# A change to a kernel

A Trainium2 kernel in raw Bass. Each change is traced through the code before it is run; then its result is given, and at the end why.

## The inputs

From the reference program:

~~~python
kernel_name = 'mk_adaln_d2_jaxref_r8_9ef1ff'
~~~

The reference program's inputs, by name, type and shape:

~~~text
L0_attn_x: float32 [2, 1024, 128]
L0_attn_Wq: float32 [128, 128]
L0_attn_bq: float32 [128]
L0_attn_Wl: float32 [128, 32]
L0_attn_bl: float32 [32]
L0_attn_Wk: float32 [32, 128]
L0_attn_bk: float32 [128]
L0_attn_Wv: float32 [32, 128]
L0_attn_bv: float32 [128]
L0_attn_Wo: float32 [128, 128]
L0_attn_bo: float32 [128]
L0_ffn_router_w: float32 [8, 128]
L0_ffn_w1_w: float32 [8, 512, 128]
L0_ffn_w1_b: float32 [8, 512]
L0_ffn_w2_w: float32 [8, 128, 512]
L0_ffn_w2_b: float32 [8, 128]
L0_ffn_wg_w: float32 [8, 512, 128]
L0_ffn_wg_b: float32 [8, 512]
L0_c: float32 [2, 128]
L0_wmod: float32 [128, 768]
L1_attn_Wq: float32 [128, 128]
L1_attn_bq: float32 [128]
L1_attn_Wk: float32 [128, 128]
L1_attn_bk: float32 [128]
L1_attn_Wv: float32 [128, 128]
L1_attn_bv: float32 [128]
L1_attn_Wo: float32 [128, 128]
L1_attn_bo: float32 [128]
L1_ffn_shared_w1: float32 [512, 128]
L1_ffn_shared_w2: float32 [128, 512]
L1_ffn_experts_w1: float32 [8, 512, 128]
L1_ffn_experts_w2: float32 [8, 128, 512]
L1_ffn_gate_w: float32 [8, 128]
L1_c: float32 [2, 128]
L1_wmod: float32 [128, 768]
~~~

## The kernel

This version passes the check below. Parts that the changes do not touch are left out, as marked.

~~~python
from contextlib import ExitStack
import numpy as np
import concourse.bass as bass
from concourse import mybir
F32 = mybir.dt.float32
BF16 = mybir.dt.bfloat16
I32 = mybir.dt.int32
ALU = mybir.AluOpType
ACT = mybir.ActivationFunctionType
AX = mybir.AxisListType
P = 128
B, S = 2, 1024
T = B * S
NT = T // P
BT = S // P
HEADS, DH = 16, 8
HG = 4
GB = HEADS // HG
NG = B * GB
LAT = 32
E, FF = 8, 512
FC = FF // P
HALF = 512
NH = T // HALF
PIECES = 3
KR = PIECES * PIECES * DH
KM = KR + PIECES
KD = PIECES * DH
KX = (2 * PIECES - 1) * DH
SCALE = float(DH) ** -0.5
EPS_LN = 1e-5
EPS_NORM = 1e-6
BIG = 1e30
TOP = 2
MT = (TOP * T + E * (P - 1)) // P
RING = 3
AHEAD = 6
ROUND = 12
SAFE_SCORE = 60.0
C_ID, C_BLOCK, C_SEL, C_IOTA = 0, 128, 256, 384
C_HEAD = C_IOTA + NT * E
C_TRI = C_HEAD + HEADS
C_ONES = C_TRI + P
C_ROW = C_ONES + P
C_STEP = C_ROW + P
C_BEFORE = C_STEP + NT
C_PAIR = C_BEFORE + E * E
C_SPARE = C_PAIR + 2 * NT
C_PART = C_SPARE + MT
C_END = C_PART + 1
(V_BQ0, V_BK0, V_BL0, V_BQ1, V_CT) = (0, 1, 2, 3, 4)
V_EPS = V_CT + 2 * B
V_END = V_EPS + 1
R_BV0, R_BKV1, R_BO1 = 0, 128, 384
R_END = 512
(A_WQ0, A_WL0, A_RT0, A_WQ1, A_WKV1, A_WO1, A_RT1) = (0, 128, 160, 168, 296, 552, 680)
A_END = 688
W1_W = 2 * FF
def build(nc, x_in, consts_in, vecs_in, rows_in, attnw_in, lowrank_in, wo0_in, wmod_in, w2b_in, hb_in, up0_in,
          down0_in, shared1_in, exp1_in, out):
    q_scr = nc.dram_tensor("q_pieces", [NG, KD + PIECES, HG * S], BF16, kind="Internal").ap()
    k_scr = nc.dram_tensor("k_pieces", [NG, KX + PIECES, HG * S], BF16, kind="Internal").ap()
    hb_scr = nc.dram_tensor("hidden_bias_pieces", [PIECES, E * 2 * FF], BF16, kind="Internal").ap()
    h_scr = nc.dram_tensor("mixture_in", [T, P], F32, kind="Internal").ap()
    y_scr = [nc.dram_tensor(f"mixture_out{l}", [TOP * T + MT * P, P], F32, kind="Internal").ap() for l in range(2)]
    with ExitStack() as ctx:
        def sb(name, shape, dt=F32):
            return ctx.enter_context(nc.sbuf_tensor(name, shape, dt))
        def ps(name, shape):
            return ctx.enter_context(nc.psum_tensor(name, shape, F32))
        def sem(name):
            return ctx.enter_context(nc.semaphore(name))
        SAB = [ps("bank01", [P, 2 * HALF]), ps("bank23", [P, 2 * HALF])]
        B4, B5, B6, B7 = (ps(f"bank{i}", [P, HALF]) for i in (4, 5, 6, 7))
        consts = sb("consts", [P, C_END])
        ident = consts[:, C_ID:C_ID + P]
        block_mask = consts[:, C_BLOCK:C_BLOCK + P]
        den_sel = consts[:, C_SEL:C_SEL + P]
        iota = consts[:, C_IOTA:C_HEAD].rearrange("p (t e) -> p t e", e=E)
        vecs = sb("vecs", [P, V_END])
        rows = sb("rows", [P, R_END])
        attnw = sb("attnw", [P, A_END])
        lowrank = sb("lowrank", [LAT, 2 * P])
        wo0 = sb("wo0", [P, GB, P])
        wo0g = sb("wo0g", [P, B, GB, P])
        wo1g = sb("wo1g", [P, B, P])
        bo1g = sb("bo1g", [P, B, P])
        w2b = sb("w2b", [E, P])
        ones3 = sb("ones3", [PIECES, P], BF16)[:, :]
        silu_c = sb("silu_c", [P, 2 * B])
        modc = sb("modc", [P, 2, 6, B])
        gmod = sb("gmod", [P, 2, 4, B, P])
        norms = sb("norms", [HEADS, B, 2, 2])
        norm_s = sb("norm_s", [HEADS, 4])
        worst = sb("worst", [1, 2])
        need_max = sb("need_max", [1, 1], mybir.dt.int32)
        X = sb("X", [P, NT, P])
        hT = sb("hT", [P, T])
        XN = sb("XN", [P, B, BT, P])
        GT = sb("GT", [P, E, NT])
        stats = sb("stats", [P, BT, 6])
        mv = sb("mv", [P, BT, 2])
        sd = sb("sd", [P, BT])
        rstd = sb("rstd", [P, BT])
        latT = sb("latT", [LAT, S])
        R5 = sb("R5", [P, E * FF])
        V_all = R5[:, 0:NG * BT * HG * DH].rearrange("p (g i h d) -> p g i h d", g=NG, i=BT, h=HG)
        Vg = R5[:, E * FF // 2:E * FF].rearrange("p (n i h d) -> p n i h d", n=2, i=BT, h=HG)
        W0dn = R5[:, :].rearrange("p (e w) -> p e w", e=E)
        R3 = sb("R3", [P, E * 2 * FF])
        Kb = R3[:, 0:HG * S].bitcast(BF16).rearrange("p (n t) -> p n t", n=2)
        Qb = R3[:, HG * S:2 * HG * S].bitcast(BF16).rearrange("p (n t) -> p n t", n=2)
        W0up = R3[:, :].rearrange("p (e w) -> p e w", e=E)
        mx = sb("mx", [P, 2, HG * BT])
        mneg = sb("mneg", [HG * BT, P])
        m3 = sb("m3", [HG * BT, 2, PIECES, P], BF16)
        gate_w = sb("gate_w", [P, 12, NT, E])
        gate_s = sb("gate_s", [P, 10, NT])
        gsel = sb("gsel", [P, TOP, NT])
        seen = sb("seen", [P, NT + 1, E])
        exp_s = sb("exp_s", [P, 3, E])
        slot = sb("slot", [P, 4, TOP, NT])
        slot_i = sb("slot_i", [P, 3, TOP, NT], I32)
        dst = sb("dst", [P, 3, MT])
        dst_i = sb("dst_i", [P, MT], I32)
        tok_i = sb("tok_i", [P, MT], I32)
        tile_w = sb("tile_w", [1, MT, E])
        tile_e = sb("tile_e", [1, MT])
        tile_i = sb("tile_i", [1, MT], I32)
        Wsh = sb("Wsh", [P, W1_W])
        R1 = sb("R1", [P, 10240])
        ACC = R1[:, E * W1_W:E * W1_W + T].rearrange("p (i d) -> p i d", d=P)
        qk32 = R1[:, 0:4 * S].rearrange("p (b n t) -> p b n t", b=B, n=2)
        pieces = R1[:, 4 * S:10 * S].bitcast(BF16).rearrange("p (b n j t) -> p b n j t", b=B, n=2, j=PIECES)
        At = R1[:, 0:NG * S].rearrange("p (g t) -> p g t", g=NG)
        W1 = R1[:, 0:E * W1_W].rearrange("p (e w) -> p e w", e=E)
        R2 = sb("R2", [P, 8192])
        wmod = R2[:, 4096:4096 + 12 * P].rearrange("p (l w) -> p l w", l=2)
        silu_cb = R2[:, 4096 + 12 * P:4096 + (12 + 2 * B) * P].rearrange("p (n d) -> p n d", d=P)
        PR = R2[:, :].rearrange("p (n h t) -> p n h t", n=4, h=HG)
        BR = R2[0:PIECES, 0:E * FF].bitcast(BF16).rearrange("p (e w) -> p e w", e=E)
        H = R2[:, 0:2 * FC * HALF].rearrange("p (n f t) -> p n f t", n=2, f=FC)
        is_lane = R2[:, 4096:6144].bitcast(BF16).rearrange("p (n m) -> p n m", m=P)
        is_tile = R2[:, 6144:6144 + TOP * NT * MT // 2].bitcast(BF16).rearrange("p (n j) -> p n j", j=MT)
        in_tile = R2[:, 6144 + TOP * NT * MT // 2:6144 + 3 * TOP * NT * MT // 2].bitcast(BF16)\
            .rearrange("p (n w j) -> p n w j", w=2, j=MT)
        Yt = R2[:, 4096:8192].rearrange("p (c i d) -> p c i d", c=TOP, i=NT)
        KVW = 2 * P + 4
        attn1 = []
        for R in (R3, R2):
            ZQ, TQ, QF = (R[:, i * S:(i + 1) * S] for i in range(3))
            TK, KF = (R[:, i * S:(i + 1) * S].rearrange("p (i d) -> p i d", i=BT) for i in (3, 4))
            KVt = R[:, 5 * S:5 * S + BT * KVW].rearrange("p (i d) -> p i d", i=BT)
            KVB = R[:, 5 * S + BT * KVW:5 * S + BT * KVW + P + HEADS]
            NRM = R[:, 3 * S:3 * S + BT * HEADS].rearrange("p (i h) -> p i h", h=HEADS)
            attn1.append((ZQ, TQ, QF, TK, KF, KVt, KVB, NRM))
        gate_scratch = gate_w[:, :, :, :].rearrange("p n t e -> p (n t e)")
        gsign = gate_scratch[:, 0:2 * 2 * B * P]
        R4 = sb("R4", [P, 2560])
        hb32 = R4[0:E, 0:2 * FF]
        hb_pieces = R4[0:E, 2 * FF:5 * FF].bitcast(BF16).rearrange("p (j w) -> p j w", j=PIECES)
        PV_sb = R4[:, 0:2 * HALF].rearrange("p (n t) -> p n t", n=2)
        den_r = R4[:, 2 * HALF:3 * HALF]
        XgT = R4[:, 0:RING * P].rearrange("p (n d) -> p n d", n=RING)
        Yg = R4[:, RING * P:2 * RING * P].rearrange("p (n d) -> p n d", n=RING)
        act_out, hid, hidT = (R2[:, 4096 + 2 * i * FF:4096 + 2 * (i + 1) * FF].rearrange("p (n w) -> p n w", n=2) for i in range(3))
        Xg = R2[:, 4096 + 6 * FF:4096 + 6 * FF + AHEAD * P].rearrange("p (n d) -> p n d", n=AHEAD)
        lat = [latT[:, :], gate_scratch[0:LAT, 0:S]]
        gT = latT[0:E, :]
        SQ = R2[:, 6144:8192].rearrange("p (n t) -> p n t", n=2)
        zero_one = R2[:, 0:4096].bitcast(BF16).rearrange("p (n t) -> p n t", n=2)
        s_vecs, s_wm, s_small, s_wts = (sem(n) for n in ("vecs_loaded", "wmod_loaded", "small_loaded", "wts_loaded"))
        s_x = [sem(f"x_loaded_{b}") for b in range(B)]
        s_w0d, s_w0u, s_w1, s_br = (sem(n) for n in ("down0_loaded", "up0_loaded", "experts1_loaded", "bias_rows_loaded"))
        s_wo0 = sem("wo0_loaded")
        s_hb, s_hbs = sem("bias_pieces_ready"), sem("bias_pieces_stored")
        s_xm, s_hst = sem("mixture_in_ready"), sem("mixture_in_stored")
        s_wsh = sem("shared_loaded")
        s_dve, s_act, s_pool = sem("dve_chain"), sem("act_chain"), sem("pool_chain")
        s_silu, s_scb, s_modmm, s_mod = sem("silu_c_ready"), sem("silu_cb_ready"), sem("mod_products"), sem("mod_ready")
        s_rowmm, s_row, s_rows = sem("mod_row_products"), sem("mod_rows_evacuated"), sem("mod_rows_ready")
        s_var, s_sd, s_xn, s_tr, s_ht = (sem(n) for n in ("var_ready", "sd_ready", "xn_ready", "xn_turned", "ht_ready"))
        s_lat, s_latsb, s_qmm, s_kmm, s_vmm = (sem(n) for n in ("lat_mm", "lat_ready", "q_mm", "k_mm", "v_mm"))
        s_qk, s_v, s_pc = sem("qk_evacuated"), sem("v_ready"), sem("pieces_ready")
        s_sq, s_nb, s_nr, s_nt, s_ntr, s_flag = (sem(n) for n in (
            "squares_ready", "norms_summed", "norms_taken", "norm_bound", "norm_bound_turned", "need_max_ready"))
        s_zo, s_scr = sem("zero_one_ready"), [sem(f"pieces_stored_{b}") for b in range(B)]
        s_scr2 = [sem("max_rows_even_stored"), sem("max_rows_odd_stored")]
        s_kq = [sem("kq_even_loaded"), sem("kq_odd_loaded")]
        s_kqx = [sem("first_max_rows_even_loaded"), sem("first_max_rows_odd_loaded")]
        s_mm, s_mred, s_mtr, s_mev, s_m3, s_m3c = (sem(n) for n in ("max_scores", "max_taken", "max_turned", "max_evac", "max_split", "max_split_chain"))
        s_kqm = [sem("max_kq_even_loaded"), sem("max_kq_odd_loaded")]
        s_vz, s_vg, s_ones = sem("vg_padding_ready"), sem("vg_ready"), sem("ones_ready")
        s_st, s_ex, s_pv, s_pve, s_den, s_denr, s_at = (sem(n) for n in (
            "scores_ready", "probs_ready", "pv_done", "pv_evacuated", "den_spread", "den_recip", "attn_normed"))
        s_wog, s_wo = sem("wo_scaled"), sem("wo_done")
        s_res = [sem(f"mixture_added_{b}") for b in range(B)]
        s_lg, s_gx, s_ge, s_gate, s_gtr, s_gts, s_b2 = (sem(n) for n in (
            "logits_ready", "gate_exp_in", "gate_exp_out", "gates_ready", "gates_turned", "gates_t_ready", "bias2_ready"))
        s_acc0 = sem("acc_started")
        s_gm, s_y, s_o, s_ac = (sem(n) for n in ("shared_up", "shared_silu", "shared_down", "shared_taken"))
        s_ch, s_cnt, s_oh, s_im, s_idx = (sem(n) for n in (
            "choices_ready", "pairs_counted", "slot_tables_ready", "slots_inverted", "indices_ready"))
        def both(name):
            return [sem(f"{name}{l}") for l in range(2)]
        s_xg = [[sem(f"gathered{l}_{v}") for v in range(AHEAD)] for l in range(2)]
        s_sc = [[sem(f"scattered{l}_{v}") for v in range(RING)] for l in range(2)]
        s_xt, s_xte, s_g, s_u, s_ga, s_hh, s_hr, s_hre, s_dn, s_ys = (both(n) for n in (
            "tile_turned", "tile_t_ready", "tile_gate_mm", "tile_up_mm", "tile_act", "tile_hidden", "tile_hidden_turned",
            "tile_hidden_t", "tile_down_mm", "tile_out"))
        s_yt = [sem(f"mixture_out_loaded_{b}") for b in range(B)]
        s_q1, s_kv1, s_kvt, s_qe, s_ke, s_qf, s_kf, s_kvm, s_kvb, s_nn, s_ot, s_ott, s_oe = (sem(n) for n in (
            "q1_mm", "kv1_mm", "kv1_ready", "q_exp_ready", "k_exp_ready", "qf_ready", "kf_ready", "kv_sum", "kv_masked",
            "num_norm", "o_ready", "o_turned", "o_t_ready"))
        s_r1 = sem("block1_attention_added")
        s_out = sem("out_stored")
        SMALL = 4
        WTS = 2
        GI = GB
        ATT_UNITS = 2 * BT
        block = ctx.enter_context(nc.Block())
        @block.sync
        def _(sp):
            def load_x(b):
                sp.dma_start(X[:, b * BT:(b + 1) * BT, :], x_in[b].rearrange("(i p) d -> p i d", p=P)).then_inc(s_x[b], 16)
            sp.dma_start(vecs[:, :], vecs_in).then_inc(s_vecs, 16)
            load_x(0)
            sp.dma_start(wmod[:, :, :], wmod_in).then_inc(s_wm, 16)
            sp.dma_start(consts[:, :], consts_in).then_inc(s_small, 16)
            sp.dma_start(attnw[:, :], attnw_in).then_inc(s_wts, 16)
            load_x(1)
            sp.dma_start(lowrank[:, :], lowrank_in).then_inc(s_wts, 16)
            sp.dma_start(rows[:, :], rows_in).then_inc(s_small, 16)
            sp.dma_start(w2b[:, :], w2b_in).then_inc(s_small, 16)
            sp.dma_start(hb32, hb_in).then_inc(s_small, 16)
            sp.dma_start(wo0[:, :, :], wo0_in).then_inc(s_wo0, 16)
            sp.dma_start(Wsh[:, :], shared1_in).then_inc(s_wsh, 16)
            sp.wait_ge(s_zo, 2)
            sp.dma_start(q_scr[:, KD:KD + PIECES, :], zero_one[0:NG * PIECES, 0, :]).then_inc(s_scr[0], 16)
            sp.dma_start(k_scr[:, KX:KX + PIECES, :], zero_one[0:NG * PIECES, 1, :]).then_inc(s_scr[0], 16)
            def load_products(g, k, signal):
                for turn in range(PIECES):
                    at = slice(turn * KD, (turn + 1) * KD)
                    sp.dma_start(Kb[at, k, :], k_scr[g, turn * DH:turn * DH + KD, :].rearrange("g r t -> (g r) t"))\
                      .then_inc(signal, 16)
                    sp.dma_start(Qb[at, k, :], q_scr[g, 0:KD, :].rearrange("g r t -> (g r) t")).then_inc(signal, 16)
            def load_max_rows(g, k, signal):
                sp.dma_start(Kb[KR:KM, k, :], k_scr[g, KX:KX + PIECES, :].rearrange("g r t -> (g r) t")).then_inc(signal, 16)
                sp.dma_start(Qb[KR:KM, k, :], q_scr[g, KD:KD + PIECES, :].rearrange("g r t -> (g r) t")).then_inc(signal, 16)
            for b in range(B):
                for n, scr in enumerate((q_scr, k_scr)):
                    sp.wait_ge(s_pc, 2 * b + n + 1)
                    for at in range((PIECES, 2 * PIECES - 1)[n]):
                        sp.dma_start(scr[b * GB:(b + 1) * GB, at * DH:(at + 1) * DH, :]
                                     .rearrange("g d (h t) -> g (d h) t", h=HG),
                                     pieces[:, b, n, at % PIECES, :]).then_inc(s_scr[b], 16)
                sp.wait_ge(s_scr[b], 16 * (2 * (b == 0) + 3 * PIECES - 1))
                if b == 0:
                    for k in range(2):
                        load_products(slice(k, k + 1), k, s_kqm[k])
                        load_max_rows(slice(k, k + 1), k, s_kqx[k])
            sp.wait_ge(s_hb, 1)
            sp.dma_start(hb_scr.rearrange("j (e w) -> e j w", e=E), hb_pieces).then_inc(s_hbs, 16)
            for k in range(2):
                sp.wait_ge(s_kqm[k], 32 * PIECES)
                sp.wait_ge(s_kqx[k], 32)
            sp.wait_ge(s_flag, 1)
            flag = sp.value_load(need_max[0:1, 0:1], min_val=0, max_val=1)
            with sp.If(flag != 0):
                with sp.Fori(1, NG // 2) as i:
                    for k in range(2):
                        sp.wait_ge(s_mm, (i * 2 + (k - 1)) * (HG * BT))
                        load_products(bass.ds(i * 2 + k, 1), k, s_kqm[k])
                for k in range(2):
                    sp.wait_ge(s_scr2[k], 16 * (NG // 2 + 1))
                sp.wait_ge(s_mm, NG * HG * BT)
                for k in range(2):
                    load_products(slice(k, k + 1), k, s_kq[k])
                    load_max_rows(slice(k, k + 1), k, s_kq[k])
            with sp.If(flag == 0):
                for k in range(2):
                    sp.sem_inc(s_kq[k], 32 * (PIECES + 1))
            with sp.Fori(1, NG // 2) as i:
                for k in range(2):
                    sp.wait_ge(s_st, (i * 2 + (k - 1)) * (2 * ATT_UNITS))
                    load_products(bass.ds(i * 2 + k, 1), k, s_kq[k])
                    load_max_rows(bass.ds(i * 2 + k, 1), k, s_kq[k])
            sp.wait_ge(s_st, NG * 2 * ATT_UNITS)
            for e in range(0, E, 2):
                sp.dma_start(W0up[:, e:e + 2, :], up0_in[:, e:e + 2, :]).then_inc(s_w0u, 16)
            sp.wait_ge(s_pv, NG * ATT_UNITS + 4)
            sp.dma_start(W0dn, down0_in).then_inc(s_w0d, 16)
            sp.wait_ge(s_hbs, 16)
            sp.dma_start(BR, hb_scr.rearrange("j (e w) -> j e w", e=E)).then_inc(s_br, 16)
            def mixture_io(layer):
                for b in range(B):
                    sp.wait_ge(s_xm, layer * B + b + 1)
                    sp.dma_start(h_scr[b * S:(b + 1) * S, :].rearrange("(i p) d -> p i d", p=P),
                                 XN[:, b]).then_inc(s_hst, 16)
                if layer == 0:
                    sp.wait_ge(s_wo, B)
                    for e in range(0, E, 2):
                        sp.dma_start(W1[:, e:e + 2, :], exp1_in[:, e:e + 2, :]).then_inc(s_w1, 16)
                for v in range(RING):
                    sp.wait_ge(s_sc[layer][v], 16 * len(range(v, MT, RING)))
                for b in range(B):
                    for c in range(TOP):
                        sp.dma_start(Yt[:, c, b * BT:(b + 1) * BT, :],
                                     y_scr[layer][c * T + b * S:c * T + (b + 1) * S, :].rearrange("(i p) d -> p i d", p=P))\
                          .then_inc(s_yt[b], 16)
            mixture_io(0)
            mixture_io(1)
            for b in range(B):
                sp.wait_ge(s_res[b], 2)
                sp.dma_start(out[b].rearrange("(i p) d -> p i d", p=P), X[:, b * BT:(b + 1) * BT, :]).then_inc(s_out, 16)
            sp.wait_ge(s_out, 16 * B)
        def add_mixture(eng, link, layer, b):
            eng.wait_ge((s_acc0, s_ac)[layer], (B, NH)[layer])
            eng.wait_ge(s_yt[b], 16 * TOP * (layer + 1))
            a, x = ACC[:, b * BT:(b + 1) * BT, :], X[:, b * BT:(b + 1) * BT, :]
            for c in range(TOP):
                y = Yt[:, c, b * BT:(b + 1) * BT, :]
                link(eng.tensor_tensor(y, y, gsel[:, c, b * BT:(b + 1) * BT].unsqueeze(2).to_broadcast([P, BT, P]), ALU.mult))
                link(eng.tensor_tensor(a, a, y, ALU.add))
            link(eng.tensor_tensor(a, a, gmod[:, layer, 1, b, :].unsqueeze(1).to_broadcast([P, BT, P]), ALU.mult))
            eng.tensor_tensor(x, x, a, ALU.add).then_inc(s_res[b], 1)
        @block.gpsimd
        def _(pool):
            count = [0]
            def link(ins):
                count[0] += 1
                ins.then_inc(s_pool, 1)
                pool.wait_ge(s_pool, count[0])
            pool.memset(zero_one[0:NG * PIECES, 0, :], 0.0).then_inc(s_zo, 1)
            pool.memset(zero_one[0:NG * PIECES, 1, :], 1.0).then_inc(s_zo, 1)
            pool.memset(ones3, 1.0).then_inc(s_ones, 1)
            pool.memset(Vg[:, :, :, :, :], 0.0).then_inc(s_vz, 1)
            pool.wait_ge(s_vz, 1)
            pool.memset(Vg[:, :, :, :, DH:DH + 1], 1.0).then_inc(s_vz, 1)
            pool.wait_ge(s_vz, 2)
            pool.wait_ge(s_small, 16 * SMALL)
            for j in range(PIECES - 1):
                link(pool.tensor_copy(hb_pieces[:, j, :], hb32))
                link(pool.tensor_tensor(hb32, hb32, hb_pieces[:, j, :], ALU.subtract))
            pool.tensor_copy(hb_pieces[:, PIECES - 1, :], hb32).then_inc(s_hb, 1)
            pool.wait_ge(s_v, B * 2)
            pool.sem_inc(s_pv, 4)
            for k in range(2):
                pool.tensor_copy(Vg[:, k, :, :, 0:DH], V_all[:, k, :, :, :]).then_inc(s_vg, 1)
            with pool.Fori(1, NG // 2) as i:
                for k in range(2):
                    pool.wait_ge(s_pv, (i * 2 + (k - 1)) * ATT_UNITS + 4)
                    pool.tensor_copy(Vg[:, k, :, :, 0:DH],
                                     V_all[:, bass.ds(i * 2 + k, 1), :, :, :].rearrange("p g i h d -> p (g i) h d")).then_inc(s_vg, 1)
            for layer in range(2):
                def gather(j):
                    pool.indirect_dma_start(Xg[:, j % AHEAD, :], None, h_scr,
                                            bass.IndirectOffsetOnAxis(tok_i[:, j:j + 1], 0)).then_inc(s_xg[layer][j % AHEAD], 16)
                for b in range(B):
                    pool.wait_ge(s_tr, (2 * layer + 1) * B + b + 1)
                    scale, shift = (gmod[:, layer, kind, b, :].unsqueeze(1).to_broadcast([P, BT, P]) for kind in (2, 3))
                    link(pool.tensor_tensor(XN[:, b], XN[:, b], scale, ALU.mult))
                    pool.tensor_tensor(XN[:, b], XN[:, b], shift, ALU.add).then_inc(s_xm, 1)
                pool.wait_ge(s_idx, layer + 1)
                pool.wait_ge(s_hst, 16 * B * (layer + 1))
                for j in range(AHEAD):
                    gather(j)
                for j in range(MT):
                    if j + AHEAD < MT:
                        pool.wait_ge(s_xt[layer], j + 1)
                        gather(j + AHEAD)
                    pool.wait_ge(s_ys[layer], j + 1)
                    pool.indirect_dma_start(y_scr[layer], bass.IndirectOffsetOnAxis(dst_i[:, j:j + 1], 0),
                                            Yg[:, j % RING, :], None).then_inc(s_sc[layer][j % RING], 16)
                add_mixture(pool, link, layer, 1)
        @block.scalar
        def _(act):
            act.wait_ge(s_vecs, 16)
            act.activation(silu_c[:, :], vecs[:, V_CT:V_EPS], ACT.Silu).then_inc(s_silu, 1)
            def spread(v):
                act.wait_ge(s_var, v + 1)
                act.activation(sd[:, :], mv[:, :, 1], ACT.Sqrt, bias=vecs[:, V_EPS:V_END]).then_inc(s_sd, 1)
            def modulate(v):
                step, b = divmod(v, B)
                layer, c = divmod(step, 2)
                act.wait_ge(s_tr, v + 1)
                for half in range(2):
                    last = act.activation(hT[:, b * S + half * HALF:b * S + (half + 1) * HALF], (B6, B7)[half][:, :],
                                          ACT.Identity, scale=modc[:, layer, 3 * c + 1, b:b + 1],
                                          bias=modc[:, layer, 3 * c, b:b + 1])
                last.then_inc(s_ht, 1)
            def latent(b):
                for half in range(2):
                    act.wait_ge(s_lat, 2 * b + half + 1)
                    act.activation(lat[b][:, half * HALF:(half + 1) * HALF], (B4, B5)[half][0:LAT, :], ACT.Identity,
                                   bias=vecs[0:LAT, V_BL0:V_BL0 + 1]).then_inc(s_latsb, 1)
            def first_piece(b, n):
                act.wait_ge((s_qmm, s_kmm)[n], b + 1)
                bias = vecs[:, V_BQ0 + n:V_BQ0 + n + 1]
                act.activation(pieces[:, b, n, 0, :], SAB[n][:, :], ACT.Identity, bias=bias)
                if b:
                    act.wait_ge(s_nb, 2 * n + 2)
                act.activation(SQ[:, n, :], SAB[n][:, :], ACT.Square, bias=bias).then_inc(s_sq, 1)
            spread(0)
            modulate(0)
            latent(0)
            spread(1)
            first_piece(0, 0)
            modulate(1)
            first_piece(0, 1)
            latent(1)
            first_piece(1, 0)
            first_piece(1, 1)
            act.wait_ge(s_rowmm, 1)
            act.activation(gmod[:, :, 0:2].rearrange("p l k b d -> p l (k b d)"),
                           SAB[0][:, :].rearrange("p (l w) -> p l w", l=2), ACT.Copy).then_inc(s_row, 1)
            act.wait_ge(s_flag, 1)
            flag = act.value_load(need_max[0:1, 0:1], min_val=0, max_val=1)
            with act.If(flag != 0):
                for k in range(2):
                    act.sem_inc(s_scr2[k], 16)
                with act.Fori(0, NG // 2) as i:
                    for k in range(2):
                        act.wait_ge(s_m3, i * 2 + k + 1)
                        act.dma_start(q_scr[bass.ds(i * 2 + k, 1), KD:KD + PIECES, :].rearrange("g r (x t) -> (g x) r t", t=P),
                                      m3[:, k, :, :]).then_inc(s_scr2[k], 16)
            act.sem_inc(s_ex, 2)
            with act.Fori(0, NG // GI) as i:
                for v in range(GI * ATT_UNITS):
                    n = i * (GI * ATT_UNITS) + v
                    for pair in range(2):
                        act.wait_ge(s_st, n * 2 + (pair + 1))
                        act.wait_ge(s_pv, n + 1)
                        act.activation(PR[:, v % 4, 2 * pair:2 * pair + 2, :], SAB[pair][:, :].rearrange("p (h t) -> p h t", h=2),
                                       ACT.Exp, scale=SCALE).then_inc(s_ex, 1)
            def gate_exp(layer):
                act.wait_ge(s_gx, layer + 1)
                if layer == 0:
                    act.activation(gate_w[:, 1], gate_w[:, 0], ACT.Exp).then_inc(s_ge, 1)
                else:
                    act.activation(gate_s[:, 5], gate_s[:, 4], ACT.Exp).then_inc(s_ge, 1)
            def expert_tiles(layer):
                def unit(j, k):
                    act.wait_ge(s_g[layer], j + 1)
                    if layer == 0:
                        act.activation(act_out[:, k % 2, :], (SAB[0][:, 0:HALF], B4[:, :])[k % 2], ACT.Gelu).then_inc(s_ga[0], 1)
                    else:
                        act.activation(hid[:, k % 2, :], SAB[0][:, (k % 2) * HALF:(k % 2 + 1) * HALF], ACT.Silu)\
                           .then_inc(s_hh[1], 1)
                with act.Fori(0, MT // 2) as i:
                    for k in range(2):
                        unit(i * 2 + k, k)
                for j in range(MT // 2 * 2, MT):
                    unit(j, j)
            for b in range(B):
                spread(B + b)
                modulate(B + b)
            gate_exp(0)
            for b in range(B):
                act.wait_ge(s_gtr, b + 1)
                act.activation(gT[:, :], SAB[1][0:E, :], ACT.Copy).then_inc(s_gts, 1)
                act.wait_ge(s_b2, b + 1)
                for half in range(2):
                    last = act.activation(ACC[:, b * BT + half * BT // 2:b * BT + (half + 1) * BT // 2, :],
                                          (B4, B5)[half][:, :].rearrange("p (i d) -> p i d", d=P), ACT.Copy)
                last.then_inc(s_acc0, 1)
            expert_tiles(0)
            def q_features(b):
                ZQ, TQ = attn1[b][:2]
                act.wait_ge(s_q1, b + 1)
                act.activation(ZQ, SAB[0][:, :], ACT.Relu, bias=vecs[:, V_BQ1:V_BQ1 + 1])
                act.activation(TQ, SAB[0][:, :], ACT.Exp, bias=vecs[:, V_BQ1:V_BQ1 + 1]).then_inc(s_qe, 1)
            def k_features(b):
                TK, KF, KVt = attn1[b][3:6]
                act.wait_ge(s_kvt, b + 1)
                act.activation(TK, KVt[:, :, 0:P], ACT.Exp)
                act.activation(KF, KVt[:, :, 0:P], ACT.Relu).then_inc(s_ke, 1)
            def attention_out(b):
                act.wait_ge(s_ott, b + 1)
                for half in range(2):
                    last = act.activation(attn1[b][1][:, half * HALF:(half + 1) * HALF], (B4, B5)[half][:, :], ACT.Copy)
                last.then_inc(s_oe, 1)
            spread(2 * B)
            modulate(2 * B)
            spread(2 * B + 1)
            q_features(0)
            modulate(2 * B + 1)
            k_features(0)
            q_features(1)
            attention_out(0)
            k_features(1)
            attention_out(1)
            for b in range(B):
                spread(3 * B + b)
                modulate(3 * B + b)
            gate_exp(1)
            act.sem_inc(s_y, 2)
            for v in range(NH):
                for f in range(FC):
                    act.wait_ge(s_gm, v * FC + f + 1)
                    if f == 0 and v >= 2:
                        act.wait_ge(s_o, v - 1)
                    act.activation(H[:, v % 2, f, :], SAB[0][:, (f % 2) * HALF:(f % 2 + 1) * HALF],
                                   ACT.Silu).then_inc(s_y, 1)
            expert_tiles(1)
        @block.vector
        def _(dve):
            count = [0]
            def link(ins):
                count[0] += 1
                ins.then_inc(s_dve, 1)
                dve.wait_ge(s_dve, count[0])
            tt, ts, stt, copy = dve.tensor_tensor, dve.tensor_scalar, dve.scalar_tensor_tensor, dve.tensor_copy
            def layer_norm(v):
                step, b = divmod(v, B)
                if step == 0:
                    dve.wait_ge(s_x[b], 16)
                xb = [X[:, b * BT + i, :] for i in range(BT)]
                for i in range(BT):
                    last = dve.bn_stats(stats[:, i, :], xb[i])
                link(last)
                for i in range(BT):
                    last = dve.bn_aggr(mv[:, i, :], stats[:, i, :])
                last.then_inc(s_var, 1)
                dve.wait_ge(s_sd, v + 1)
                link(dve.reciprocal(rstd[:, :], sd[:, :]))
                if step >= 1:
                    dve.wait_ge(s_tr, v - 1)
                if step == 2:
                    dve.wait_ge(s_hst, 16 * (b + 1))
                for i in range(BT):
                    last = ts(XN[:, b, i, :], xb[i], mv[:, i, 0:1], rstd[:, i:i + 1], ALU.subtract, ALU.mult)
                last.then_inc(s_xn, 1)
            dve.wait_ge(s_silu, 1)
            copy(silu_cb[:, :, :], silu_c[:, :].unsqueeze(2).to_broadcast([P, 2 * B, P])).then_inc(s_scb, 1)
            layer_norm(0)
            dve.wait_ge(s_modmm, 1)
            link(copy(modc[:, :, :, :], B4[:, 0:2 * 6 * B].rearrange("p (l c b) -> p l c b", l=2, c=6)))
            for c in (1, 4):
                last = ts(modc[:, :, c, :], modc[:, :, c, :], 1.0, None, ALU.add)
            last.then_inc(s_mod, 1)
            layer_norm(1)
            def later_pieces(b, n):
                dve.wait_ge(s_sq, 2 * b + n + 1)
                z = qk32[:, b, n, :]
                stt(out=z, in0=SAB[n][:, :], scalar=vecs[:, V_BQ0 + n:V_BQ0 + n + 1], in1=pieces[:, b, n, 0, :],
                    op0=ALU.add, op1=ALU.subtract).then_inc(s_qk, 1)
                dve.wait_ge(s_qk, 2 * b + n + 1)
                link(copy(pieces[:, b, n, 1, :], z))
                tt(pieces[:, b, n, 2, :], z, pieces[:, b, n, 1, :], ALU.subtract).then_inc(s_pc, 1)
            def values(b):
                for half in range(2):
                    dve.wait_ge(s_vmm, 2 * b + half + 1)
                    for i in range(BT // 2):
                        last = tt(V_all[:, b * GB:(b + 1) * GB, half * BT // 2 + i, :, :],
                                  (B4, B5)[half][:, i * P:(i + 1) * P].rearrange("p (g h d) -> p g h d", g=GB, h=HG),
                                  rows[:, R_BV0:R_BV0 + P].rearrange("p (g h d) -> p g h d", g=GB, h=HG), ALU.add)
                    last.then_inc(s_v, 1)
            dve.wait_ge(s_small, 16 * SMALL)
            for b in range(B):
                later_pieces(b, 0)
                later_pieces(b, 1)
                values(b)
                for n in range(2):
                    for half in range(2):
                        dve.wait_ge(s_nb, (2 * b + n) * 2 + half + 1)
                        dve.tensor_reduce(norms[:, b, n, half:half + 1], (B6, B7)[half][0:HEADS, :], AX.X,
                                          ALU.max).then_inc(s_nr, 1)
            dve.wait_ge(s_nr, 4 * B)
            link(dve.tensor_reduce(norm_s[:, :], norms[:, :, :, :].rearrange("p b n h -> p (b n) h"), AX.X, ALU.max))
            for b in range(B):
                last = tt(norms[:, b, 0, 0:1], norm_s[:, 2 * b:2 * b + 1], norm_s[:, 2 * b + 1:2 * b + 2], ALU.mult)
            link(last)
            tt(norm_s[:, 0:1], norms[:, 0, 0, 0:1], norms[:, 1, 0, 0:1], ALU.max).then_inc(s_nt, 1)
            dve.wait_ge(s_rowmm, 1)
            for kind in (2, 3):
                last = copy(gmod[:, :, kind].rearrange("p l b d -> p l (b d)"),
                            SAB[1][:, :].rearrange("p (l k w) -> p l k w", l=2, k=2)[:, :, kind - 2, :])
            last.then_inc(s_row, 1)
            dve.wait_ge(s_ntr, 1)
            link(dve.tensor_reduce(worst[:, 0:1], B6[0:1, 0:HEADS], AX.X, ALU.max))
            link(ts(worst[:, 1:2], worst[:, 0:1], (SAFE_SCORE / SCALE) ** 2, None, ALU.is_le))
            ts(need_max[:, :], worst[:, 1:2], -1.0, 1.0, ALU.mult, ALU.add).then_inc(s_flag, 1)
            dve.wait_ge(s_flag, 1)
            flag = dve.value_load(need_max[0:1, 0:1], min_val=0, max_val=1)
            with dve.If(flag != 0):
                dve.sem_inc(s_mred, 2)
                with dve.Fori(0, NG // 2) as i:
                    for k in range(2):
                        g = i * 2 + k
                        for item in range(HG * BT):
                            dve.wait_ge(s_mm, g * (HG * BT) + (item + 1))
                            dve.tensor_reduce(mx[:, k, item:item + 1], SAB[item % 2][:, :], AX.X, ALU.max).then_inc(s_mred, 1)
                        dve.wait_ge(s_mtr, g + 1)
                        ts(mneg[:, :], B4[0:HG * BT, 0:P], -1.0, None, ALU.mult).then_inc(s_m3c, 1)
                        dve.wait_ge(s_m3c, g * 5 + 1)
                        dve.wait_ge(s_scr2[k], i * 16 + 16)
                        copy(m3[:, k, 0, :], mneg[:, :]).then_inc(s_m3c, 1)
                        dve.wait_ge(s_m3c, g * 5 + 2)
                        tt(mneg[:, :], mneg[:, :], m3[:, k, 0, :], ALU.subtract).then_inc(s_m3c, 1)
                        dve.wait_ge(s_m3c, g * 5 + 3)
                        copy(m3[:, k, 1, :], mneg[:, :]).then_inc(s_m3c, 1)
                        dve.wait_ge(s_m3c, g * 5 + 4)
                        tt(mneg[:, :], mneg[:, :], m3[:, k, 1, :], ALU.subtract).then_inc(s_m3c, 1)
                        dve.wait_ge(s_m3c, g * 5 + 5)
                        copy(m3[:, k, 2, :], mneg[:, :]).then_inc(s_m3, 1)
            dve.wait_ge(s_row, 2)
            link(ts(gmod[:, :, 2].rearrange("p l b d -> p l (b d)"), gmod[:, :, 2].rearrange("p l b d -> p l (b d)"),
                    1.0, None, ALU.add))
            gm = gmod[:, :, 0:2].rearrange("p l k b d -> p l (k b d)")
            gs = gsign.rearrange("p (l w) -> p l w", l=2)
            link(ts(gs, gm, 0.0, None, ALU.is_ge))
            link(ts(gs, gs, 2.0, -1.0, ALU.mult, ALU.add))
            link(stt(out=gm, in0=gm, scalar=-1.0, in1=gm, op0=ALU.mult, op1=ALU.max))
            stt(out=gm, in0=gm, scalar=0.25, in1=gs, op0=ALU.max, op1=ALU.mult).then_inc(s_rows, 1)
            dve.wait_ge(s_rows, 1)
            dve.wait_ge(s_wo0, 16)
            for b in range(B):
                tt(wo0g[:, b], wo0[:, :, :], gmod[:, 0, 0, b, :].unsqueeze(1).to_broadcast([P, GB, P]), ALU.mult).then_inc(s_wog, 1)
                tt(wo1g[:, b], attnw[:, A_WO1:A_WO1 + P], gmod[:, 1, 0, b, :], ALU.mult).then_inc(s_wog, 1)
                link(tt(bo1g[:, b], rows[:, R_BO1:R_BO1 + P], gmod[:, 1, 0, b, :], ALU.mult))
# ... lines 622 to 651 left out
            def wide(col, n=E):
                return col.unsqueeze(2).to_broadcast([P, col.shape[1], n])
# ... lines 654 to 736 left out
            def indices(layer):
                dve.wait_ge(s_im, layer + 1)
                lane, pair = B7[:, 0:MT], B7[:, MT:2 * MT]
                link(copy(dst[:, 0, :], pair))
                link(stt(out=dst[:, 1, :], in0=dst[:, 0, :], scalar=float(P), in1=lane, op0=ALU.mult, op1=ALU.add))
                link(ts(dst[:, 0, :], dst[:, 0, :], 0.0, None, ALU.is_equal))
                link(tt(dst[:, 0, :], dst[:, 0, :], consts[:, C_SPARE:C_SPARE + MT], ALU.mult))
                link(stt(out=dst[:, 1, :], in0=dst[:, 1, :], scalar=-float(P), in1=dst[:, 0, :], op0=ALU.add, op1=ALU.add))
                link(copy(dst_i[:, :], dst[:, 1, :]))
                ts(tok_i[:, :], dst_i[:, :], T - 1, None, ALU.bitwise_and).then_inc(s_idx, 1)
            def expert_tiles(layer):
                def turned_in(i, k):
                    dve.wait_ge(s_xt[layer], i * ROUND + (k + 1))
                    copy(XgT[:, k % RING, :], B6[:, 0:P]).then_inc(s_xte[layer], 1)
                def multiply(i, k):
                    dve.wait_ge(s_u[0], i * ROUND + (k + 1))
                    dve.wait_ge(s_ga[0], i * ROUND + (k + 1))
                    tt(hid[:, k % 2, :], (SAB[0][:, HALF:2 * HALF], B5[:, :])[k % 2], act_out[:, k % 2, :],
                       ALU.mult).then_inc(s_hh[0], 1)
                def turned_hidden(i, k):
                    dve.wait_ge(s_hr[layer], i * ROUND + (k + 1))
                    copy(hidT[:, k % 2, :], SAB[1][:, 0:HALF]).then_inc(s_hre[layer], 1)
                def out(i, k):
                    dve.wait_ge(s_dn[layer], i * ROUND + (k + 1))
                    if not isinstance(i, int) or i * ROUND + k >= RING:
                        dve.wait_ge(s_sc[layer][k % RING], i * (ROUND // RING * 16) + k // RING * 16)
                    copy(Yg[:, k % RING, :], SAB[1][:, HALF:HALF + P]).then_inc(s_ys[layer], 1)
                def unit(i, k):
                    j = i * ROUND + k if isinstance(i, int) else ROUND
                    if layer == 0 and j < MT:
                        multiply(i, k)
                    if j >= 2:
                        out(i, k - 2)
                    if 1 <= j < MT + 1:
                        turned_hidden(i, k - 1)
                    if j + 2 < MT:
                        turned_in(i, k + 2)
# ... lines 774 to 790 left out
            def keys_values(b):
                KVt = attn1[b][5]
                dve.wait_ge(s_kv1, b + 1)
                for src, i0, ni in ((SAB[1], 0, 4), (B4, 4, 2), (B5, 6, 2)):
                    last = tt(KVt[:, i0:i0 + ni, 0:2 * P], src[:, :].rearrange("p (i d) -> p i d", d=2 * P),
                              rows[:, R_BKV1:R_BKV1 + 2 * P].unsqueeze(1).to_broadcast([P, ni, 2 * P]), ALU.add)
                last.then_inc(s_kvt, 1)
            def features(b):
                ZQ, TQ, QF = attn1[b][:3]
                dve.wait_ge(s_qe, b + 1)
                stt(out=QF, in0=TQ, scalar=1.0, in1=ZQ, op0=ALU.min, op1=ALU.add).then_inc(s_qf, 1)
            def key_features(b):
                TK, KF = attn1[b][3:5]
                dve.wait_ge(s_ke, b + 1)
                stt(out=KF, in0=TK, scalar=1.0, in1=KF, op0=ALU.min, op1=ALU.add).then_inc(s_kf, 1)
            def own_head(b):
                KVB = attn1[b][6]
                dve.wait_ge(s_kvm, b + 1)
                tt(KVB[:, 0:P], B6[:, 0:P], block_mask, ALU.mult)
                ts(KVB[:, P:P + HEADS], block_mask.rearrange("p (h d) -> p h d", h=HEADS)[:, :, 0], B6[:, P:P + 1], None,
                   ALU.mult).then_inc(s_kvb, 1)
            def normalise(b):
                ZQ, NRM = attn1[b][0], attn1[b][7]
                dve.wait_ge(s_nn, b + 1)
                link(ts(NRM, B7[:, 0:BT * HEADS].rearrange("p (i h) -> p i h", h=HEADS), EPS_NORM, None, ALU.max))
                link(dve.reciprocal(NRM, NRM))
                tt(ZQ.rearrange("p (i h d) -> p i h d", i=BT, h=HEADS),
                   SAB[1][:, :].rearrange("p (i h d) -> p i h d", i=BT, h=HEADS),
                   NRM.unsqueeze(3).to_broadcast([P, BT, HEADS, DH]), ALU.mult).then_inc(s_ot, 1)
# ... lines 820 to 839 left out
            def shared_out(v):
                dve.wait_ge(s_o, v + 1)
                copy(ACC[:, v * (HALF // P):(v + 1) * (HALF // P), :],
                     (B4, B5)[v % 2][:, :].rearrange("p (i d) -> p i d", d=P)).then_inc(s_ac, 1)
# ... lines 844 to 853 left out
        def _(pe):
# ... lines 855 to 862 left out
            def turn(v):
                pe.wait_ge(s_xn, v + 1)
                if v:
                    pe.wait_ge(s_ht, v)
                for i in range(BT):
                    last = pe.transpose((B6, B7)[i // 4][:, (i % 4) * P:(i % 4 + 1) * P], XN[:, v % B, i, :], ident)
                last.then_inc(s_tr, 1)
            def latent(b):
                pe.wait_ge(s_ht, b + 1)
                if b:
                    pe.wait_ge(s_v, 2 * b)
                for half in range(2):
                    h = hT[:, b * S + half * HALF:b * S + (half + 1) * HALF]
                    mm((B4, B5)[half][0:LAT, :], attnw[:, A_WL0:A_WL0 + LAT], h, start=True, stop=True).then_inc(s_lat, 1)
            def queries(b):
                if b:
                    pe.wait_ge(s_qk, 2 * b - 1)
                for half in range(2):
                    h = hT[:, b * S + half * HALF:b * S + (half + 1) * HALF]
                    last = mm(SAB[0][:, half * HALF:(half + 1) * HALF], attnw[:, A_WQ0:A_WQ0 + P], h, start=True, stop=True)
                last.then_inc(s_qmm, 1)
# ... lines 884 to 897 left out
            def norms_of(b):
                for n in range(2):
                    pe.wait_ge(s_sq, 2 * b + n + 1)
                    for half in range(2):
                        if b or n:
                            pe.wait_ge(s_nr, (2 * b + n - 1) * 2 + half + 1)
                        mm((B6, B7)[half][0:HEADS, :], consts[:, C_HEAD:C_HEAD + HEADS], SQ[:, n, half * HALF:(half + 1) * HALF],
                           start=True, stop=True).then_inc(s_nb, 1)
# ... lines 906 to 950 left out
                def spread_den(r):
                    pe.wait_ge(s_pve, i * (2 * GI) + (r + 3))
                    pe.wait_ge(s_denr, i * (2 * GI) + (r + 1))
                    mm(B6[:, :], den_sel, PV_sb[:, r % 2, :], start=True, stop=True).then_inc(s_den, 1)
# ... lines 955 to 990 left out
            def router(layer, b):
                pe.wait_ge(s_ht, (2 * layer + 1) * B + b + 1)
                for t in range(b * BT, (b + 1) * BT):
                    c = (A_RT0, A_RT1)[layer]
                    last = mm(SAB[0][:, t * E:(t + 1) * E], hT[:, t * P:(t + 1) * P], attnw[:, c:c + E],
                              start=True, stop=True)
                if b == B - 1:
                    last.then_inc(s_lg, 1)
            def count_pairs(layer):
                pe.wait_ge(s_ch, layer + 1)
                pe.wait_ge(s_ht, (2 * layer + 2) * B)
                for n, c in enumerate((C_TRI, C_ONES)):
                    last = mm(B6[:, n * P:(n + 1) * P], consts[:, c:c + P], gate_w[:, 9].rearrange("p t e -> p (t e)"),
                              start=True, stop=True)
                last.then_inc(s_cnt, 1)
            def invert_slots(layer):
                pe.wait_ge(s_oh, layer + 1)
                for n in range(TOP * NT):
                    last = mm(B7[:, 0:2 * MT], is_lane[:, n, :], in_tile[:, n, :, :].rearrange("p w j -> p (w j)"),
                              start=(n == 0), stop=(n == TOP * NT - 1))
                last.then_inc(s_im, 1)
# ... lines 1012 to 1015 left out
                def load_expert(i, k):
                    return pe.value_load(tile_i[0:1, bass.ds(i * ROUND + k, 1)], min_val=0, max_val=E - 1)
                def turn_in(i, k):
                    pe.wait_ge(s_xg[layer][k % AHEAD], i * (ROUND // AHEAD * 16) + (k // AHEAD + 1) * 16)
                    if not isinstance(i, int) or i * ROUND + k:
                        pe.wait_ge(s_xte[layer], i * ROUND + k)
                    pe.transpose(B6[:, 0:P], Xg[:, k % AHEAD, :], ident).then_inc(s_xt[layer], 1)
# ... lines 1023 to 1037 left out
                def down_product(i, k):
                    pe.wait_ge(s_hre[layer], i * ROUND + (k + 1))
                    if not isinstance(i, int) or i * ROUND + k:
                        pe.wait_ge(s_ys[layer], i * ROUND + k)
                    for f in range(FC):
                        last = mm(SAB[1][:, HALF:HALF + P], hidT[:, k % 2, f * P:(f + 1) * P],
                                  down[:, bass.ds(expert[k % ROUND], 1), o + f * P:o + (f + 1) * P].rearrange("p e w -> p (e w)"),
                                  start=(f == 0), stop=(f == FC - 1))
                    last.then_inc(s_dn[layer], 1)
                def turn_hidden(i, k):
                    pe.wait_ge(s_hh[layer], i * ROUND + (k + 1))
                    for f in range(FC):
                        last = pe.transpose(SAB[1][:, f * P:(f + 1) * P], hid[:, k % 2, f * P:(f + 1) * P], ident)
                    last.then_inc(s_hr[layer], 1)
                def unit(i, k):
                    j = i * ROUND + k if isinstance(i, int) else ROUND
                    if j < MT:
                        up_products(i, k)
                    if j >= 2:
                        down_product(i, k - 2)
                    if 1 <= j < MT + 1:
                        turn_hidden(i, k - 1)
                    if j + 2 < MT:
                        turn_in(i, k + 2)
# ... lines 1062 to 1100 left out
            def queries(b):
                pe.wait_ge(s_ht, 2 * B + b + 1)
                if b:
                    pe.wait_ge(s_qe, b)
                for half in range(2):
                    last = mm(SAB[0][:, half * HALF:(half + 1) * HALF], attnw[:, A_WQ1:A_WQ1 + P],
                              hT[:, b * S + half * HALF:b * S + (half + 1) * HALF], start=True, stop=True)
                last.then_inc(s_q1, 1)
            def keys_values(b):
                if b:
                    pe.wait_ge(s_oe, b)
                for t in range(BT):
                    dst = SAB[1][:, t * 2 * P:(t + 1) * 2 * P] if t < 4 else (B4, B5)[(t - 4) // 2][:, (t % 2) * 2 * P:(t % 2 + 1) * 2 * P]
                    last = mm(dst, hT[:, b * S + t * P:b * S + (t + 1) * P], attnw[:, A_WKV1:A_WKV1 + 2 * P],
                              start=True, stop=True)
                last.then_inc(s_kv1, 1)
            def sum_keys_values(b):
                KF, KVt = attn1[b][4:6]
                pe.wait_ge(s_kf, b + 1)
                for t in range(BT):
                    last = mm(B6[:, 0:P + 1], KF[:, t, :], KVt[:, t, P:2 * P + 1], start=(t == 0), stop=(t == BT - 1))
                last.then_inc(s_kvm, 1)
            def outputs(b):
                QF, KVB = attn1[b][2], attn1[b][6]
                pe.wait_ge(s_kvb, b + 1)
                pe.wait_ge(s_qf, b + 1)
                for t in range(BT):
                    mm(SAB[1][:, t * P:(t + 1) * P], QF[:, t * P:(t + 1) * P], KVB[:, 0:P], start=True, stop=True)
                    last = mm(B7[:, t * HEADS:(t + 1) * HEADS], QF[:, t * P:(t + 1) * P], KVB[:, P:P + HEADS],
                              start=True, stop=True)
                last.then_inc(s_nn, 1)
            def turn_outputs(b):
                pe.wait_ge(s_ot, b + 1)
                for t in range(BT):
                    last = pe.transpose((B4, B5)[t // 4][:, (t % 4) * P:(t % 4 + 1) * P], attn1[b][0][:, t * P:(t + 1) * P],
                                        ident)
                last.then_inc(s_ott, 1)
            def project(b):
                pe.wait_ge(s_oe, b + 1)
                pe.wait_ge(s_qe, B)
                if b:
                    pe.wait_ge(s_r1, b)
                for t in range(BT):
                    last = mm(SAB[0][:, t * P:(t + 1) * P], attn1[b][1][:, t * P:(t + 1) * P], wo1g[:, b, :],
                              start=True, stop=True)
                last.then_inc(s_wo, 1)
# ... lines 1147 to 1164 left out
            def shared_up(v, f):
                pe.wait_ge(s_y, v * FC + f + 1)
                mm(SAB[0][:, (f % 2) * HALF:(f % 2 + 1) * HALF], Wsh[:, f * P:(f + 1) * P], hT[:, v * HALF:(v + 1) * HALF],
                   start=True, stop=True).then_inc(s_gm, 1)
            def shared_down(v, t):
                if t == 0:
                    pe.wait_ge(s_y, v * FC + FC + 2)
                    if v >= 2:
                        pe.wait_ge(s_ac, v - 1)
                for f in range(FC):
                    last = mm((B4, B5)[v % 2][:, t * P:(t + 1) * P], H[:, v % 2, f, t * P:(t + 1) * P],
                              Wsh[:, FF + f * P:FF + (f + 1) * P], start=(f == 0), stop=(f == FC - 1))
                if t == HALF // P - 1:
                    last.then_inc(s_o, 1)
# ... lines 1179 to 1192 left out
def kernel(**inputs):
# ... lines 1194 to 1202 left out
    consts[:, C_IOTA:C_HEAD] = np.tile(np.arange(E), NT)
# ... lines 1204 to 1212 left out
    def turned(w):
        return w.reshape(w.shape[:-1] + (GB, HG, DH)).swapaxes(-1, -2).reshape(w.shape)
# ... lines 1215 to 1233 left out
    def up(w):
        return w.transpose(0, 2, 1)
    def down(w):
        return w.transpose(0, 2, 1).reshape(-1, FC, P, P).transpose(0, 2, 1, 3).reshape(-1, P, FF)
    def by_lane(w):
        return w.transpose(1, 0, 2)
# ... lines 1240 to 1246 left out
    for name, x in (("x", a["L0_attn_x"]), ("consts", consts), ("vecs", vecs), ("rows", rows), ("attnw", attnw),
# ... lines 1248 to 1251 left out
        args.append(nc.dram_tensor(name + "_dram", x.shape, mybir.dt.from_np(x.dtype), kind="ExternalInput").ap())
    out = nc.dram_tensor("out_dram", (B, S, P), F32, kind="ExternalOutput").ap()
# ... lines 1254 to 1257 left out
~~~

## The check

Each version is built for the chip and then run in the instruction-level simulator with its race detector on. The run must end, and the outputs must be finite and agree with the reference within bounds. A version can fail by a data race, a semaphore race, a deadlock, NaN or inf, wrong values, a read of memory that it has not written, or a refusal by the build. The simulator fills memory that was never written with NaN and refuses most reads of bytes that still belong to an earlier tile.

## Change 1, to the kernel above

~~~diff
--- before.py
+++ after.py
@@ -36,7 +36,7 @@
 RING = 3
 AHEAD = 6
 ROUND = 12
-SAFE_SCORE = 60.0
+SAFE_SCORE = 1.0
 C_ID, C_BLOCK, C_SEL, C_IOTA = 0, 128, 256, 384
 C_HEAD = C_IOTA + NT * E
 C_TRI = C_HEAD + HEADS
~~~

### Trace

1. The only hunk changes `SAFE_SCORE` from 60.0 to 1.0. It feeds `(SAFE_SCORE / SCALE) ** 2` in the `is_le` that fills `worst[:, 1:2]`, and so `need_max`. With SCALE = 8^-0.5 the threshold falls from 28800 to 8. No shape, bank or increment changes; which side of `flag` runs may change. The guarded side touches Kb/Qb, SAB, B4, mx, mneg, m3, q_scr, k_scr, s_mm, s_mred, s_mtr, s_m3, s_m3c, s_scr2, s_kqm, s_kq.

2. Which value does the flag take? `ts(need_max[:, :], worst[:, 1:2], -1.0, 1.0, ALU.mult, ALU.add)` gives 1 when the bound exceeds 8. The bound is a product of the largest squared norms of q and k over heads of eight entries, so projections of unit-variance rows can plausibly exceed it. Flag 1 is assumed below; flag 0 leaves the run as before. Both values lie within `min_val=0, max_val=1`, and `s_flag` orders the reads on the printed engines.

3. Sync, guarded side: NG = 8, so i runs 1..3. At i=1,k=0 it waits s_mm >= 32 and loads group 2 over group 0; k=1 waits 64 for group 3; i=2,k=0 waits 96 for group 4; i=3,k=1 waits 6*32+32 = 224 for group 7. HG*BT = 32 score items make a group, so slot k is overwritten only after group g-2 has been multiplied. Each load adds 6*16 = 96 to s_kqm[k]. Before the branch sync itself waited 96 and 32, so the first loads have landed.

4. Does s_kq receive the same total on either side? The skipped side adds 32*4 = 128. The guarded side runs `load_products` (96) and `load_max_rows` (32) per slot: 128. The later loop adds 128 per group in both cases, so the counts agree.

5. Vector loop, first trip: `dve.sem_inc(s_mred, 2)` gives two free SAB halves. Items 0..31 wait s_mm 1..32 and reduce `SAB[item % 2]` into mx[:, 0, item]. After s_mtr >= 1, B4[0:32, 0:128] goes to mneg, [32,128]. The output is SBUF, and the single PSUM input is legal. The five s_m3c increments are waited as 1,2,3,4,5. Middle g=3: base 15, waits 16..20. Last g=7: base 35, waits 36..40. Every mneg/m3 read-after-write has a completion wait, as the Trainium skill requires even within VectorE.

6. Can m3 be overwritten while a store reads it? ScalarE first adds 16 to each s_scr2[k]; the vector wait is `i * 16 + 16`. At i=0 it needs 16. At i=1 it needs 32, the full count of the i=0 store. At i=3 it needs 64, so three stores have landed. Final totals are 16+4*16 = 80, and sync waits 16*(4+1) = 80. Only one store per slot is in flight, so partial counts do not mix.

7. Store shape: q_scr group rows 24..26 hold 4096 columns, split as x=32, t=128, against m3[:, k] of [32,3,128]. The K side holds ones in its three rows, so the rows add the negated maximum before `ACT.Exp, scale=SCALE`. The maximum is unscaled on both sides; softmax is unchanged and the three pieces carry almost all fp32 bits.

8. Does the store of group 0 race with the zeros or with the early max-row read? Zeros are covered by the s_scr[0] wait before any products load, then the s_kqm, s_mm, s_m3 chain. The early `load_max_rows(..., s_kqx[k])` reads q_scr[0] and q_scr[1]; sync waits s_kqx, but the ScalarE store follows only s_m3. Whether the TensorE waits s_kqx before its maximum products stands in the omitted lines 906 to 950, so this cannot be settled. Groups 2 and above have no early read.

9. Could attention take banks or slots too early? Sync begins the s_kq reload only after s_scr2 reaches 80 on both slots and s_mm reaches 256. The last m3 store follows the last B4 read and all SAB reductions. For a consumer waiting on s_kq, B4 and SAB are then free. The TensorE waits are omitted.

10. Is there a cycle? The vector waits s_mm and s_mtr; ScalarE waits s_m3; sync waits s_mm. The two s_row increments precede the branch on their engines, and Pool's value copies need s_v and s_pv. The printed chain always moves forward, since store g frees only g+2.

11. The lowered threshold selects a complete alternative whose counts agree at first, middle and last trips. The riskiest access is the ScalarE store into q_scr rows KD..KD+2: its later reads are closed by `sp.wait_ge(s_scr2[k], 16 * (NG // 2 + 1))`, while the early read depends on an unprinted wait. The forecast is a pass, with a data race there as the main residual risk.

Verdict before the run: it passes the check (chance of passing: 82 in 100).

### Result

The version failed with a data race.

~~~text
RaceCondition: Single-core race (core 0)
WRITE(q_pieces) without proper synchronization with prior op READ(q_pieces) that updates first_max_rows_even_loaded to 32, but this WRITE only waited on first_max_rows_even_loaded >= 0. Both are SDMA packets (numbered per (queue, engine) ring, over the whole run, in the order their producers registered them): prior is packets on HWDGE queue of SP (qSPDynamicHW) engines 0,1,2 (#29 on engine 0); current is packets on HWDGE queue of Activation (qActDynamicHW) engines 0,1,2,3,4,5,6,7,8,9,10,11,12,13,14,15 (#0 on engine 0): different DMA queues, and nothing but a waited semaphore orders packets acr [cut]
Prior Instruction I-85 :  SP DMACopy out=[dt.bfloat16@R3_set+1187840:[[16384, 3], [1, 4096]]] in=[dt.bfloat16@q_pieces_set+98304:[[4096, 3], [1, 4096]]] queue=qSPDynamicHW mode=Copy oob_is_err=True cce_op=AluOpType.bypass single_packet=False ant_dge_precooked=True  update:S[first_max_rows_even_loaded]+=16
Current Instruction I-1123 : ACT DMACopy out=[dt.bfloat16@q_pieces_set:R[Activation_tmp_1121][[128, 32], [4096, 3], [1, 128]], R64[Activation_bcreg1_lo:Activation_bcreg1_hi]] in=[dt.bfloat16@m3_set:[[768, 32], [128, 3], [1, 128]], R64[Activation_bcreg1_lo:Activation_bcreg1_hi]] queue=qActDynamicHW mode=Copy oob_is_err=True cce_op=AluOpType.bypass single_packet=False ant_dge_precooked=True  update:S[max_rows_even_stored]+=16
~~~

## Trying a fix

Step 8 found this fault: I-85 is the early Q-side `load_max_rows(..., s_kqx[k])` read, I-1123 the ScalarE store for k=0. ScalarE must itself wait for 32 on `s_kqx[k]`, in both slots, before its first store; this covers the odd slot too.

~~~diff
--- before.py
+++ after.py
@@ -419,4 +419,5 @@
             with act.If(flag != 0):
                 for k in range(2):
+                    act.wait_ge(s_kqx[k], 32)
                     act.sem_inc(s_scr2[k], 16)
                 with act.Fori(0, NG // 2) as i:
~~~

Each slot's early load adds 2 * 16 = 32 to `s_kqx[k]` and nothing printed adds more, so the wait proves both reads complete before any store. Sync issues those loads before it waits for the flag, so no cycle forms. `s_scr2` still totals 80. The remaining risk is a second fault on the guarded side, in the left-out TensorE lines, which the first stop could have hidden; the printed counts there agree. Chance of passing: 86 in 100.

The patched version passed the check.

The run confirms that the early reads of both slots now complete before ScalarE stores, and that the guarded side passes with no second fault; the patched version was not run on a chip. The patch cures the fault and keeps the lowered threshold. The try said that ScalarE must itself wait, which is too strict: a wait for 32 on `s_kqx[k]` earlier in the chain that leads to `s_m3`, on VectorE for example, would order the store too. The patch orders slightly more than is needed: even the store of slot 0 now waits for the early read of slot 1. Waiting for each slot just before its first store would be narrower.

## Why change 1 failed

The rule, in the message and in the DMA page of the Trainium skill, is that different queues are ordered only by a waited completion semaphore. Sync's own `sp.wait_ge(s_kqx[k], 32)` orders only sync's later work, and the first store does not depend on that. In the unchanged kernel the branch was evidently not taken, so the same lines lay dormant.

The missing order is real, but the bytes look dead: under flag 1 SP reloads rows KR:KM through `s_kq` after `s_scr2` reaches 80. Maximum products that used those rows would need the `s_kqx` wait whose absence was reported. Harm to values is therefore unlikely; not run.

The trace in hindsight. Step 8 found the exact pair, then left it open, and step 11 forecast a pass. That counted on a possible TensorE wait. Printed code argued against one: inside the maximum loop sync calls only `load_products(..., s_kqm[k])`, never `load_max_rows`, so rows KR:KM are likely no inputs of the maximum products, and the early max rows have their own semaphore `s_kqx`. The run bears out that the chain `s_kqm`, `s_mm`, `s_m3` carried no completion of the early read.

Step 3 also miscounts: at i=3, k=1 the wait is (6+0)*32 = 192, not 224. That is the end of group 5, which used the slot before group 7, so its conclusion holds. The counts of 128, 80 and 16..20 recount correctly.

To carry over. When a changed threshold enables a dormant branch, check each write in it against DMA reads of the same bytes issued before the branch. Within one ring a later packet's write already comes after an earlier packet's read. Otherwise the write must depend, directly or through other engines, on a wait or an explicit drain that proves the read complete, and another engine's wait does not count unless the write depends on it.
